# A change to a kernel

A Trainium2 kernel in raw Bass. Each change is traced through the code before it is run; then its result is given, and at the end why.

## The inputs

From the reference program:

~~~python
kernel_name = 'mk_audio_tower_d2_tok_audfeat256_r4_e47ce2'
~~~

The reference program's inputs, by name, type and shape:

~~~text
x: float32 [32, 512, 128]
L0_tok_kernel: float32 [3, 128, 64]
L0_tok_bias: float32 [64]
L0_tok_beta: float32 [64]
L0_tok_moving_mean: float32 [64]
L0_tok_moving_var: float32 [64]
L0_attn_Q: float32 [8, 32, 64]
L0_attn_K: float32 [8, 32, 64]
L0_attn_VO: float32 [8, 64, 64]
L0_ffn_W1: float32 [64, 256]
L0_ffn_b1: float32 [256]
L0_ffn_Wg: float32 [256, 8]
L0_ffn_bg: float32 [8]
L0_ffn_Wd: float32 [8, 256, 64]
L0_ffn_bd: float32 [8, 64]
L1_attn_Wq: float32 [64, 64]
L1_attn_Wk: float32 [64, 64]
L1_attn_Wv: float32 [64, 64]
L1_attn_Wo: float32 [64, 64]
L1_ffn_router_w1: float32 [64, 32]
L1_ffn_router_b1: float32 [32]
L1_ffn_router_w2: float32 [32, 6]
L1_ffn_router_b2: float32 [6]
L1_ffn_expert_w1: float32 [6, 64, 64]
L1_ffn_expert_b1: float32 [6, 64]
L1_ffn_expert_w2: float32 [6, 64, 64]
L1_ffn_expert_b2: float32 [6, 64]
L1_ffn_expert_w3: float32 [6, 64, 64]
L1_ffn_expert_b3: float32 [6, 64]
~~~

## The kernel

This version passes the check below. Parts that the changes do not touch are left out, as marked.

~~~python
import concourse.bass as bass
import concourse.mybir as mybir
from contextlib import ExitStack
F32 = mybir.dt.float32
F16 = mybir.dt.float16
BF16 = mybir.dt.bfloat16
I32 = mybir.dt.int32
ALU = mybir.AluOpType
ACT = mybir.ActivationFunctionType
AX = mybir.AxisListType.X
P = 128
B, T_IN, C_IN = 32, 512, 128
TAPS, D = 3, 64
T = T_IN - TAPS + 1
NB = T_IN // P
H0, R0 = 8, 32
PAIRS = H0 // 2
HID, E0 = 256, 8
HB = HID // P
E1, RH = 6, 32
EP = E1 // 2
SLOTS = H0 * NB
TAIL = T - (NB - 1) * P
XS, WS = 64.0, 256.0
ZS = 1.0 / 128.0
ONE = 512.0
LIN = XS * WS
LOGIT = LIN * ZS * XS
LN_EPS, BN_EPS = 1e-5, 1e-3
TINY = 1e-30
W_HID, W_Z, W_V, W_R, W_E = 0, HID, HID + D, HID + 2 * D, HID + 2 * D + RH
W_ALL = W_E + E1 * D
SEGMENTS = [(W_HID, W_Z), (W_Z, W_V), (W_V, W_R), (W_R, W_E), (W_E, W_ALL)]
SG_HID, SG_Z, SG_V, SG_R, SG_E = range(H0, H0 + 5)
N_SG = H0 + 5
R_D, R_3, R_G, R_L = 0, E0 * D, E0 * D + E1 * D, E0 * D + E1 * D + NB * E0
R_ALL = R_L + NB * E1
LAG = {"front": 0, "attn": 1, "mid": 2, "late": 3}
STEPS = B + max(LAG.values())
TURNS = [
# ... lines 41 to 59 left out
    (22, "mid", "y", 1), (22, "late", "e2", 1),
    (23, "front", "z", 1), (23, "attn", "shift", 7),
    (24, "mid", "y", 2),
    (25, "mid", "y", 3), (25, "late", "e2", 2),
    (26, "late", "o", 0),
    (27, "front", "z", 2), (27, "front", "shift", 0),
    (28, "late", "o", 1),
    (29, "late", "o", 2),
# ... lines 68 to 73 stand in the diff
Y_SLOTS = [slot for slot, _, what, _ in TURNS if what == "y"]
O_SLOTS = [slot for slot, _, what, _ in TURNS if what == "o"]
def begun(b):
# ... lines 77 to 80 left out
    def __init__(self, sem, per, unit=1):
        self.sem, self.per, self.unit = sem, per, unit
# ... lines 83 to 89 left out
class Chain:
    def __init__(self, sem, per):
        self.sem, self.per, self.n = sem, per, 0
    def link(self, eng, b, ins):
        ins.then_inc(self.sem, 1)
        self.n += 1
        eng.wait_ge(self.sem, b * self.per + self.n)
# ... lines 97 to 99 left out
def tower(nc, x, kern, bias, beta, mean, var, Q, K, VO, W1, b1, Wg, bg, Wd, bd, Wq, Wk, Wv, Wo,
          rw1, rb1, rw2, rb2, ew1, eb1, ew2, eb2, ew3, eb3, out):
    ctx = ExitStack()
    with ctx:
        def sb(name, shape, dt=F32):
            return ctx.enter_context(nc.sbuf_tensor(name, shape, dt))
        def ps(name):
            return ctx.enter_context(nc.psum_tensor(name, [P, 512], F32))
        def sem(name):
            return ctx.enter_context(nc.semaphore(name))
        def signal(name, per=1, unit=1):
            return Signal(sem(name), per, unit)
        q_dup = sb("q_dup", [R0, H0, 2, D])
        k_raw = sb("k_raw", [R0, H0, D])
        q_first = sb("q_first", [R0, H0, 2, 1])
        k_first = sb("k_first", [R0, H0, 1])
        wq_dup = sb("wq_dup", [D, 2, D])
        wv_dup = sb("wv_dup", [D, 2, D])
        wk_raw = sb("wk_raw", [D, D])
        wo_raw = sb("wo_raw", [D, D])
        wo_t = sb("wo_t", [D, D])
        w_raw = sb("w_raw", [P, W_ALL])
        w_nrm = sb("w_nrm", [P, W_ALL])
        a_nrm = sb("a_nrm", [P, H0, D])
        w_hi = sb("w_hi", [P, W_ALL], F16)
        w_lo = sb("w_lo", [P, W_ALL], F16)
        a_w = sb("a_w", [P, H0, 2, 2, D], F16)
        z_w = sb("z_w", [P, 2, 2, D], F16)
        amax = sb("amax", [P, N_SG])
        sigma = sb("sigma", [P, N_SG])
        rsigma = sb("rsigma", [P, N_SG])
        exp_scale = sb("exp_scale", [P, H0])
        hid_scale = sb("hid_scale", [P, 1])
        unscale = sb("unscale", [P, N_SG])
        rescale = sb("rescale", [P, N_SG])
        vo_w = sb("vo_w", [P, PAIRS, P])
        wd_w = sb("wd_w", [P, HB, E0 * D])
        wg_w = sb("wg_w", [P, HB, E0])
        b1_c = sb("b1_c", [P, HB])
        rw2_w = sb("rw2_w", [RH, E1])
        rb1_c = sb("rb1_c", [RH, 1])
        e2_w = sb("e2_w", [P, EP, P])
        e3_w = sb("e3_w", [P, EP, P])
        eb1_c = sb("eb1_c", [P, EP])
        eb2_c = sb("eb2_c", [P, EP])
        row = sb("row", [1, R_ALL])
        row_rest = sb("row_rest", [1, 2, R_ALL])
        row_part = sb("row_part", [1, 3, R_ALL], BF16)
        bias_rows = sb("bias_rows", [3, R_ALL], BF16)
        ones_rows = sb("ones_rows", [3, P], BF16)
        k_raw0 = sb("k_raw0", [P, TAPS, D])
        k_sign = sb("k_sign", [P, TAPS, D], BF16)
        bn_raw = sb("bn_raw", [P, 4, D])
        bn_inv = sb("bn_inv", [P, D])
        bn_exp = sb("bn_exp", [P, D])
# ... lines 155 to 160 stand in the diff
        row_no = sb("row_no", [P, NB], I32)
        row_scale = sb("row_scale", [P, NB])
        rank_i = sb("rank_i", [P, E0], I32)
        rank = sb("rank", [P, E0])
        minus_half = sb("minus_half", [P, NB])
        per_one = sb("per_one", [P, NB])
        vo_first = sb("vo_first", [P, PAIRS, D])
# ... lines 168 to 193 left out
        g_max, g_sum, g_inv, g_top = (sb(n, [P, NB]) for n in ("g_max", "g_sum", "g_inv", "g_top"))
        g_off, g_exp, g_key, g_hot, gate = (
# ... lines 196 to 207 left out
        r_off, r_exp, r_p, r_key, r_hot, r_rest, r_is2, r_key2, r_hot2, r_g1, r_g2, r_gate = (
            sb(n, [P, NB, E1]) for n in ("r_off", "r_exp", "r_p", "r_key", "r_hot", "r_rest", "r_is2",
# ... lines 210 to 212 left out
        o_tmp = [sb(f"o_tmp{i}", [P, E1, D]) for i in range(2)]
        out_sb = sb("out_sb", [P, NB, D])
        s_bank = [ps(f"s_bank{i}") for i in range(2)]
        m_bank = [ps(f"m_bank{i}") for i in range(2)]
# ... lines 217 to 231 stand in the diff
        rows_in = sem("rows_in")
        ready = sem("ready")
        x_loaded = signal("x_loaded", 1, 16)
        stored = signal("stored", 2, 16)
        sums_moved = signal("sums_moved", PAIRS, 16)
# ... lines 237 to 270 left out
        gate_exp = signal("gate_exp")
# ... lines 272 to 276 left out
        router_exp = signal("router_exp", 2)
# ... lines 278 to 328 left out
        def active(i, stage):
            return not isinstance(i, int) or 0 <= i - LAG[stage] < B
        def last_use(i, at):
            j, p = i, at
            while True:
                p -= 1
# ... lines 335 to 406 stand in the diff
                    if begun(b - 1):
                        sp.wait_ge(sums_ready.sem, sums_ready.at(b - 1))
                    sp.dma_start(sum_rows[2 * p:2 * p + 2, :], context[0:D + 1:D, p, :]).then_inc(sums_moved.sem, 16)
                if active(i, "front"):
                    b = i
                    if begun(b - 1):
                        sp.wait_ge(signs_ready.sem, signs_ready.at(b - 1))
                    sp.dma_start(x_in[:], x[b].rearrange("(n p) c -> p n c", p=P)).then_inc(x_loaded.sem, 16)
                if active(i, "mid"):
                    move_sums(i - LAG["mid"], PAIRS - 1)
                if active(i, "attn"):
                    for p in range(PAIRS - 1):
                        move_sums(i - LAG["attn"], p)
                if active(i, "late"):
                    b = i - LAG["late"]
                    sp.wait_ge(out_ready.sem, out_ready.at(b, NB - 1))
# ... lines 423 to 435 stand in the diff
                ins.then_inc(pool_setup, 1)
                n += 1
                pool.wait_ge(pool_setup, n)
            for t in (id32, id16, idb):
# ... lines 440 to 453 stand in the diff
                link(g.memset(t[:, :, 0:1], 1.0))
            link(g.memset(ln[0]["parts"][:, :, 0:1], ONE))
            link(g.memset(ln[0]["parts"][:, :, D:D + 1], 0.0))
# ... lines 457 to 465 stand in the diff
                                ALU.pow).then_inc(factor_ready[stage].sem, 1)
            def tree(chain, b, t, n_parts, last_in, last_out, last_sem):
# ... lines 468 to 475 left out
            def body(i, parity):
                for n in range(SLOTS):
                    for _, stage, what, k in turns_of(n):
                        if what == "z" and active(i, stage):
# ... lines 480 to 483 left out
                            g.tensor_tensor(z_t[k][:, 1, :], z_whole[k % 2][:], z_t[k][:, 0, :],
                                            ALU.subtract).then_inc(heads_lo_in.sem, 1)
                    h, t = divmod(n + M_AHEAD, NB)
                    if t == NB - 1:
                        b = i if h >= H0 else i - LAG["attn"]
                        h %= H0
                        if active(i, "attn" if b is not i else "front"):
                            pool.wait_ge(max_ready.sem, max_ready.at(b, NB * h + NB - 1))
                            g.tensor_tensor(shift[:, NB * h:NB * (h + 1)], neg_max[:, NB * h:NB * (h + 1)],
                                            per_one[:], ALU.mult).then_inc(shift_ready.sem, 1)
                    if active(i, "mid"):
# ... lines 495 to 499 left out
                        if n in Y_SLOTS:
                            t = Y_SLOTS.index(n)
                            pool.wait_ge(experts0_in.sem, experts0_in.at(b, t))
                            if t == 0:
# ... lines 504 to 516 stand in the diff
                            pool.wait_ge(experts1_in.sem, experts1_in.at(b, t))
                            if t == 0:
# ... lines 519 to 525 stand in the diff
                if active(i, "late"):
                    po_late.end()
            each_iteration(pool, body)
# ... lines 529 to 535 stand in the diff
                if what == "xq":
                    act.wait_ge(x_turned.sem, x_turned.at(b))
# ... lines 538 to 545 left out
                elif what == "xt2":
                    act.wait_ge(rows2_turned.sem, rows2_turned.at(b))
                    if begun(b - 1):
                        act.wait_ge(hidden_ready.sem, hidden_ready.at(b - 1, HB - 1))
# ... lines 550 to 583 left out
                elif what == "hid" and k == HB - 1:
                    if begun(b - 1):
                        act.wait_ge(experts0_ready.sem, experts0_ready.at(b - 1, NB - 1))
                    for m in range(HB):
                        act.wait_ge(hidden_ready.sem, hidden_ready.at(b, m))
                        a.activation(hid[:, m, :], g_bank[(at - (HB - 1 - m)) % G_BANKS][:], ACT.Gelu,
                                     bias=b1_c[:, m:m + 1], scale=hid_scale[:, 0:1]).then_inc(hidden_in.sem, 1)
                elif what == "rh":
# ... lines 592 to 594 left out
                    a.activation(r_hid[:], G[0:RH, :], ACT.Relu, bias=rb1_c[:, 0:1]).then_inc(router_hidden_in.sem, 1)
                elif what == "e1":
# ... lines 597 to 599 left out
                    a.activation(e1_t[:, k, :], G[:], ACT.Relu, bias=eb1_c[:, k:k + 1]).then_inc(layer1_in.sem, 1)
                elif what == "e2":
# ... lines 602 to 604 left out
                    a.activation(e2_t[:, k, :], G[:], ACT.Relu, bias=eb2_c[:, k:k + 1]).then_inc(layer2_in.sem, 1)
# ... lines 606 to 613 left out
            def store_context(b, p):
                act.wait_ge(contexts_ready.sem, contexts_ready.at(b, NB * p + NB - 1))
                if begun(b - 1):
                    act.wait_ge(attended.sem, attended.at(b - 1, NB - 1))
                if begun(b - 1):
                    act.wait_ge(sums_moved.sem, sums_moved.at(b - 1, p))
                a.activation(context[:, p, :], c_bank[:], ACT.Copy).then_inc(contexts_in.sem, 1)
            def body(i, parity):
                for n in range(SLOTS):
                    mine = turns_of(n)
                    for turn in mine[:1]:
                        if active(i, turn[1]):
                            store_turn(i, parity, *turn)
                    if n >= 1 and active(i, "attn"):
# ... lines 628 to 650 stand in the diff
            n_setup = 0
            def setup(ins):
                nonlocal n_setup
                ins.then_inc(dve_setup, 1)
                n_setup += 1
# ... lines 656 to 723 stand in the diff
                chain.link(dve, b, v.tensor_scalar(w["mu"][:], w["sum"][:], -1.0 / D, None, ALU.mult))
                chain.link(dve, b, v.tensor_tensor(w["d"][:], src[:], over(w["mu"][:, :, None], [P, NB, D]), ALU.add))
            def ln_var(chain, b, which):
                w = ln[which - 1]
                chain.link(dve, b, v.tensor_tensor(w["sq"][:], w["d"][:], w["d"][:], ALU.mult))
                chain.link(dve, b, v.reduce_sum(w["sum2"][:], w["sq"][:], axis=AX))
                v.tensor_scalar(w["var"][:], w["sum2"][:], 1.0 / (D * XS * XS), LN_EPS / (XS * XS),
                                ALU.mult, ALU.add).then_inc(var_ready[which].sem, 1)
            def ln_parts(chain, b, which, dst):
# ... lines 733 to 741 left out
                v.tensor_tensor(w["parts"][:, :, f_lo], dst[:, :, f], w["parts"][:, :, f],
                                ALU.subtract).then_inc(parts_ready[which].sem, 1)
            def ranked(n):
                return over(rank[:, None, 0:n], [P, NB, n])
            def store_turn(i, parity, at, stage, what, k):
                b = i - LAG[stage]
                G = g_bank[at % G_BANKS]
                if what == "zl":
                    dve.wait_ge(late_hi_in.sem, late_hi_in.at(b))
                    v.scalar_tensor_tensor(out=zl_t[:, 1, :], in0=G[:], scalar=ZS, in1=zl_t[:, 0, :],
                                           op0=ALU.mult, op1=ALU.subtract).then_inc(late_lo_in.sem, 1)
                elif what == "conv":
# ... lines 754 to 757 left out
                    v.tensor_tensor(h[:], G[:, 0:NB * D].rearrange("p (n d) -> p n d", n=NB),
                                    over(bn_scale[:, None, :], [P, NB, D]), ALU.mult).then_inc(conv_in.sem, 1)
                    dve.wait_ge(conv_in.sem, conv_in.at(b))
                    ve_front.link(dve, b, v.tensor_tensor(h[:], h[:], over(bn_shift[:, None, :], [P, NB, D]), ALU.add))
                elif what == "vo":
# ... lines 763 to 767 left out
                    v.tensor_tensor(vo_tmp[k % 2][:], G[:].rearrange("p (h d) -> p h d", h=H0),
                                    over(inv, [P, H0, D]), ALU.mult).then_inc(attended_in.sem, 1)
                elif what == "sums":
                    dve.wait_ge(sums_ready.sem, sums_ready.at(b))
                    v.reciprocal(row_inv[:], G[:, 0:SLOTS]).then_inc(sums_inverted.sem, 1)
                    dve.wait_ge(sums_inverted.sem, sums_inverted.at(b))
                elif what == "gate":
# ... lines 775 to 777 left out
                    v.tensor_tensor(g_off[:], logits, over(g_max[:, :, None], [P, NB, E0]),
                                    ALU.subtract).then_inc(gate_offsets.sem, 1)
                elif what == "y":
# ... lines 781 to 786 left out
                    v.tensor_tensor(y_tmp[k % 2][:], G[:].rearrange("p (e d) -> p e d", e=E0),
                                    over(gate[:, k, :, None], [P, E0, D]), ALU.mult).then_inc(experts0_in.sem, 1)
                elif what == "lg":
# ... lines 790 to 794 left out
                    v.scalar_tensor_tensor(out=att_t[:, k, k * P:512], in0=G[:, 0:wide], scalar=0.0,
                                           in1=causal[:, 0:wide], op0=ALU.max, op1=ALU.mult).then_inc(logits_in.sem, 1)
                elif what == "av":
                    dve.wait_ge(late_contexts.sem, late_contexts.at(b))
                    v.tensor_tensor(av_tmp[:], G[:, 0:NB * D].rearrange("p (n d) -> p n d", n=NB),
                                    over(row_scale[:, :, None], [P, NB, D]), ALU.mult).then_inc(late_contexts_in.sem, 1)
# ... lines 801 to 806 left out
                elif what == "rl":
# ... lines 808 to 810 left out
                    v.tensor_tensor(r_off[:], logits, over(r_max[:, :, None], [P, NB, E1]),
                                    ALU.subtract).then_inc(router_offsets.sem, 1)
                elif what == "o":
# ... lines 814 to 819 left out
                    v.tensor_tensor(o_tmp[k % 2][:], G[:, 0:E1 * D].rearrange("p (e d) -> p e d", e=E1),
                                    over(r_gate[:, k, :, None], [P, E1, D]), ALU.mult).then_inc(experts1_in.sem, 1)
            def finish_gate(b):
                def link(ins):
                    ve_mid.link(dve, b, ins)
                dve.wait_ge(gate_exp.sem, gate_exp.at(b))
# ... lines 826 to 830 left out
                v.tensor_tensor(gate[:], g_hot[:], over(g_inv[:, :, None], [P, NB, E0]), ALU.mult).then_inc(gate_ready.sem, 1)
            def route(b):
                def link(ins):
                    ve_late.link(dve, b, ins)
                dve.wait_ge(router_exp.sem, router_exp.at(b, 0))
# ... lines 836 to 842 left out
            def route_second(b):
                def link(ins):
                    ve_late.link(dve, b, ins)
# ... lines 846 to 850 left out
                v.tensor_tensor(r_gap[:], r_second[:], r_inv[:], ALU.subtract).then_inc(gap_ready.sem, 1)
            def finish_route(b):
                def link(ins):
                    ve_late.link(dve, b, ins)
                dve.wait_ge(router_exp.sem, router_exp.at(b, 1))
# ... lines 856 to 861 left out
            def body(i, parity):
                for n in range(SLOTS):
# ... lines 864 to 867 left out
                    m, b = (n + M_AHEAD) % SLOTS, i if n + M_AHEAD >= SLOTS else i - LAG["attn"]
                    if active(i, "front" if b is i else "attn"):
# ... lines 870 to 872 left out
                        v.tensor_reduce(neg_max[:, m:m + 1], m_bank[m % 2][:, 0:T], axis=AX, op=ALU.max,
                                        negate=True).then_inc(max_ready.sem, 1)
                    for turn in mine[2:]:
# ... lines 876 to 925 stand in the diff
                if active(i, "mid"):
# ... lines 927 to 933 stand in the diff
            def product(dst, pairs, start=True):
                for n, (lhs, rhs) in enumerate(pairs):
# ... lines 936 to 951 stand in the diff
                b = i - LAG[stage]
                G, read_out = g_bank[at % G_BANKS], last_use(i, at)
                blk = slice(k * P, (k + 1) * P)
                if what == "xq":
                    pe.wait_ge(signs_ready.sem, signs_ready.at(b))
                    pe.wait_ge(*read_out)
                    for n in range(NB):
                        last = t_.transpose(G[:].bitcast(BF16)[:, n * P:(n + 1) * P], x_sign[:, n, :], idb[:])
# ... lines 960 to 989 left out
                elif what == "sums":
                    pe.wait_ge(sums_moved.sem, sums_moved.at(b, PAIRS - 1))
# ... lines 992 to 996 left out
                elif what == "vo":
                    if k == 0:
                        pe.wait_ge(contexts_in.sem, contexts_in.at(b, PAIRS - 1))
# ... lines 1000 to 1009 left out
                elif what == "gate":
                    pe.wait_ge(hidden_in.sem, hidden_in.at(b, HB - 1))
# ... lines 1012 to 1109 left out
            def body(i, parity):
                for n in range(SLOTS):
# ... lines 1112 to 1123 left out
                    elif active(i, "attn"):
                        scores_max(i - 1, 1 - parity, n + M_AHEAD)
                    for x_ in mine[2:]:
                        if active(i, x_[1]):
                            turn(i, parity, *x_)
                    if n % 2 == 0:
                        p, j = divmod(n // 2 - 2, NB)
                        if p >= 0 and active(i, "attn"):
# ... lines 1132 to 1138 stand in the diff
        'L1_ffn_router_w1', 'L1_ffn_router_b1', 'L1_ffn_router_w2', 'L1_ffn_router_b2',
        'L1_ffn_expert_w1', 'L1_ffn_expert_b1', 'L1_ffn_expert_w2', 'L1_ffn_expert_b2',
        'L1_ffn_expert_w3', 'L1_ffn_expert_b3']
# ... lines 1142 to 1156 left out
~~~

## The check

Each version is built for the chip and then run in the instruction-level simulator with its race detector on. The run must end, and the outputs must be finite and agree with the reference within bounds. A version can fail by a data race, a semaphore race, a deadlock, NaN or inf, wrong values, a read of memory that it has not written, or a refusal by the build. The simulator fills memory that was never written with NaN and refuses most reads of bytes that still belong to an earlier tile.

## Change 1, to the kernel above

~~~diff
--- before.py
+++ after.py
@@ -68,6 +68,14 @@
     (30, "late", "o", 3),
     (31, "front", "z", 3), (31, "front", "shift", 1), (31, "mid", "xt3", 0),
 ]
+STEP_AT = {
+    "signs": 7, "centre1": 13, "var1": 14, "factor1": 14, "parts1": 15,
+    "centre2": 9, "var2": 10, "factor2": 11, "parts2": 12, "gate_exp": 18, "gate": 18,
+    "centre3": 27, "var3": 28, "factor3": 29, "parts3": 30,
+    "centre4": 11, "var4": 12, "factor4": 13, "parts4": 14,
+    "router_exp": 20, "route": 20, "second": 21, "second_exp": 22, "route_end": 23,
+    "store_context": 3,
+}
 G_BANKS = 3
 M_AHEAD = 10
 VO_SLOTS = [slot for slot, _, what, _ in TURNS if what == "vo"]
@@ -155,6 +163,9 @@
         bn_scale = sb("bn_scale", [P, D])
         bn_shift = sb("bn_shift", [P, D])
         id32 = sb("id32", [P, P])
+        ones32 = sb("ones32", [H0, P])
+        top = sb("top", [H0, 1])
+        peak = sb("peak", [H0, H0])
         id16 = sb("id16", [P, P], F16)
         idb = sb("idb", [P, P], BF16)
         causal = sb("causal", [P, 512])
@@ -217,15 +228,20 @@
         c_bank = ps("c_bank")
         g_bank = [ps(f"g_bank{i}") for i in range(G_BANKS)]
         zeroed = sem("zeroed")
+        front_weights_in = sem("front_weights_in")
         weights_in = sem("weights_in")
         consts_made = sem("consts_made")
         pool_setup = sem("pool_setup")
         dve_setup = sem("dve_setup")
         first_off = sem("first_off")
+        heads_folded = sem("heads_folded")
         folded = sem("folded")
         wo_ready = sem("wo_ready")
         amax_ready = sem("amax_ready")
+        amax_turned = sem("amax_turned")
+        peak_ready = sem("peak_ready")
         sigma_ready = sem("sigma_ready")
+        front_ready = sem("front_ready")
         bn_var = sem("bn_var")
         bn_pow = sem("bn_pow")
         rows_split = sem("rows_split")
@@ -335,72 +351,84 @@
                 if p < 0:
                     j, p = j - 1, p + len(TURNS)
                 if isinstance(j, int) and j < 0:
-                    return zeroed, 3
+                    return consts_made, 1
                 _, stage, what, k = TURNS[p]
                 if p % G_BANKS == at % G_BANKS and active(j, stage):
                     read = READ_OUT[what]
                     return read.sem, read.at(j - LAG[stage], k)
         def turns_of(n):
             return [(at, stage, what, k) for at, (slot, stage, what, k) in enumerate(TURNS) if slot == n]
-        def each_iteration(eng, body):
+        def each_iteration(eng, body, after_first=None, after_second=None):
             first = max(LAG.values()) + 1
             for i in range(first):
                 body(i, i % 2)
+                if i == 0 and after_first:
+                    after_first()
+                if i == 1 and after_second:
+                    after_second()
             with eng.Fori(first // 2, B // 2) as two:
                 body(two * 2, 0)
                 body(two * 2 + 1, 1)
             for i in range(B, STEPS):
                 body(i, i % 2)
-        LOADS = 5 + 12 + 3 + HB + 4 + 2 + 2 * NB + 12
+        FRONT_LOADS = 8
+        LOADS = 10 + 2 + HB + 4 + 2 + 2 * NB + 12
         block = ctx.enter_context(nc.Block())
         @block.sync
         def _(sp):
-            n = 0
             def load(dst, src):
                 nonlocal n
-                sp.dma_start(dst, src).then_inc(weights_in, 16)
+                sp.dma_start(dst, src).then_inc(arrived, 16)
                 n += 1
+            n, arrived = 0, front_weights_in
             with nc.allow_non_contiguous_dma(reason="weights, once"):
+                for c in range(2):
+                    load(q_dup[:, :, c, :], Q.rearrange("h r d -> r h d"))
+                load(k_raw[:], K.rearrange("h r d -> r h d"))
                 load(k_raw0[:], kern.rearrange("k c o -> c k o"))
                 for i, v in enumerate((bias, mean, var, beta)):
                     load(bn_raw[:, i, :], v.partition_broadcast(P))
-                for c in range(2):
-                    load(q_dup[:, :, c, :], Q.rearrange("h r d -> r h d"))
-                    load(wq_dup[:, c, :], Wq)
-                    load(wv_dup[:, c, :], Wv)
-                    half = w_raw[D * c:D * c + D, :]
-                    load(half[:, W_HID:W_Z], W1)
-                    load(half[:, W_R:W_E], rw1)
-                    load(half[:, W_E:W_ALL].rearrange("d (e h) -> d e h", e=E1),
-                         ew1.rearrange("e d h -> d e h"))
-                load(k_raw[:], K.rearrange("h r d -> r h d"))
-                load(wk_raw[:], Wk)
-                load(wo_raw[:], Wo)
-                for m in range(HB):
-                    load(wd_w[:, m, :].rearrange("j (e c) -> j e c", e=E0),
-                         Wd[:, m * P:(m + 1) * P, :].rearrange("e j c -> j e c"))
-                load(wg_w[:], Wg.rearrange("(m j) e -> j m e", m=HB))
-                load(b1_c[:], b1.rearrange("(m j) -> j m", m=HB))
-                load(rw2_w[:], rw2)
-                load(rb1_c[:], rb1.rearrange("(r o) -> r o", o=1))
-                load(row[:, R_D:R_3], bd.rearrange("(o e) c -> o (e c)", o=1))
-                load(row[:, R_3:R_G], eb3.rearrange("(o e) c -> o (e c)", o=1))
-                for t in range(NB):
-                    load(row[:, R_G + t * E0:R_G + (t + 1) * E0], bg.rearrange("(o e) -> o e", o=1))
-                    load(row[:, R_L + t * E1:R_L + (t + 1) * E1], rb2.rearrange("(o e) -> o e", o=1))
-                sp.wait_ge(zeroed, 3)
-                for c in range(2):
-                    half = slice(D * c, D * c + D)
-                    load(vo_w[half, :, half], VO.rearrange("(p s) d e -> s d p e", s=2)[c])
-                    load(vo_first[half, :, :], VO.rearrange("(p s) d e -> s d p e", s=2)[c, 0].partition_broadcast(D))
-                    load(e2_w[half, :, half], ew2.rearrange("(p s) d e -> s d p e", s=2)[c])
-                    load(e3_w[half, :, half], ew3.rearrange("(p s) d e -> s d p e", s=2)[c])
-                    load(eb1_c[half, :], eb1.rearrange("(p s) h -> s h p", s=2)[c])
-                    load(eb2_c[half, :], eb2.rearrange("(p s) h -> s h p", s=2)[c])
-            assert n == LOADS, n
-            sp.wait_ge(rows_split, 1)
-            for r in range(3):
-                sp.dma_start(bias_rows[r:r + 1, :], row_part[:, r, :]).then_inc(rows_in, 16)
+            assert n == FRONT_LOADS, n
+            def load_rest():
+                nonlocal n, arrived
+                n, arrived = 0, weights_in
+                with nc.allow_non_contiguous_dma(reason="weights, once"):
+                    load(wo_raw[:], Wo)
+                    load(wk_raw[:], Wk)
+                    for c in range(2):
+                        load(wq_dup[:, c, :], Wq)
+                        load(wv_dup[:, c, :], Wv)
+                        half = w_raw[D * c:D * c + D, :]
+                        load(half[:, W_HID:W_Z], W1)
+                        load(half[:, W_R:W_E], rw1)
+                        load(half[:, W_E:W_ALL].rearrange("d (e h) -> d e h", e=E1),
+                             ew1.rearrange("e d h -> d e h"))
+                    load(row[:, R_D:R_3], bd.rearrange("(o e) c -> o (e c)", o=1))
+                    load(row[:, R_3:R_G], eb3.rearrange("(o e) c -> o (e c)", o=1))
+                    for t in range(NB):
+                        load(row[:, R_G + t * E0:R_G + (t + 1) * E0], bg.rearrange("(o e) -> o e", o=1))
+                        load(row[:, R_L + t * E1:R_L + (t + 1) * E1], rb2.rearrange("(o e) -> o e", o=1))
+                    for m in range(HB):
+                        load(wd_w[:, m, :].rearrange("j (e c) -> j e c", e=E0),
+                             Wd[:, m * P:(m + 1) * P, :].rearrange("e j c -> j e c"))
+                    load(wg_w[:], Wg.rearrange("(m j) e -> j m e", m=HB))
+                    load(b1_c[:], b1.rearrange("(m j) -> j m", m=HB))
+                    load(rw2_w[:], rw2)
+                    load(rb1_c[:], rb1.rearrange("(r o) -> r o", o=1))
+                    sp.wait_ge(zeroed, 3)
+                    for c in range(2):
+                        half = slice(D * c, D * c + D)
+                        load(vo_w[half, :, half], VO.rearrange("(p s) d e -> s d p e", s=2)[c])
+                        load(vo_first[half, :, :], VO.rearrange("(p s) d e -> s d p e", s=2)[c, 0].partition_broadcast(D))
+                        load(e2_w[half, :, half], ew2.rearrange("(p s) d e -> s d p e", s=2)[c])
+                        load(e3_w[half, :, half], ew3.rearrange("(p s) d e -> s d p e", s=2)[c])
+                        load(eb1_c[half, :], eb1.rearrange("(p s) h -> s h p", s=2)[c])
+                        load(eb2_c[half, :], eb2.rearrange("(p s) h -> s h p", s=2)[c])
+                assert n == LOADS, n
+            def move_rows():
+                sp.wait_ge(rows_split, 1)
+                for r in range(3):
+                    sp.dma_start(bias_rows[r:r + 1, :], row_part[:, r, :]).then_inc(rows_in, 16)
             def body(i, parity):
                 def move_sums(b, p):
                     sp.wait_ge(contexts_in.sem, contexts_in.at(b, p))
@@ -423,13 +451,11 @@
                     sp.dma_start(out[b, 0:T - TAIL, :].rearrange("(n p) c -> p n c", p=P),
                                  out_sb[:, 0:NB - 1, :]).then_inc(stored.sem, 16)
                     sp.dma_start(out[b, T - TAIL:T, :], out_sb[0:TAIL, NB - 1, :]).then_inc(stored.sem, 16)
-            each_iteration(sp, body)
+            each_iteration(sp, body, after_first=load_rest, after_second=move_rows)
             sp.wait_ge(stored.sem, stored.at(B - 1, 1))
         @block.gpsimd
         def _(pool):
             g = nc.gpsimd
-            for t in (vo_w, e2_w, e3_w):
-                g.memset(t[:], 0.0).then_inc(zeroed, 1)
             n = 0
             def link(ins):
                 nonlocal n
@@ -440,14 +466,9 @@
                 link(g.memset(t[:], 0.0))
                 link(g.affine_select(out=t[:], in_=t[:], compare_op=ALU.not_equal, fill=1.0, base=0,
                                      pattern=[[-1, P]], channel_multiplier=1))
-            link(g.memset(causal[:], 1.0))
-            link(g.affine_select(out=causal[:], in_=causal[:], compare_op=ALU.is_ge, fill=0.0, base=0,
-                                 pattern=[[1, 512]], channel_multiplier=-1))
-            link(g.iota(row_no[:], pattern=[[P, NB]], base=0, channel_multiplier=1))
-            link(g.iota(rank_i[:], pattern=[[-1, E0]], base=E0, channel_multiplier=0))
             link(g.memset(minus_half[:], -0.5))
             link(g.memset(bn_exp[:], -0.5))
-            link(g.memset(ones_rows[:], 1.0))
+            link(g.memset(ones32[:], 1.0))
             link(g.memset(xq_t[:, T_IN:], 0.0))
             link(g.memset(per_one[:], 1.0 / ONE))
             for t in xn1:
@@ -457,9 +478,14 @@
             g.memset(xq_t[:, 0:T_IN], 0.0).then_inc(consts_made, 1)
             pool.wait_ge(bn_var, 1)
             g.tensor_tensor(bn_inv[:], bn_raw[:, 2, :], bn_exp[:], ALU.pow).then_inc(bn_pow, 1)
-            pool.wait_ge(amax_ready, 1)
-            g.partition_all_reduce(sigma[:], amax[:], P, bass.bass_isa.ReduceOp.max).then_inc(sigma_ready, 1)
-            pool.wait_ge(ready, 1)
+            for t in (vo_w, e2_w, e3_w):
+                g.memset(t[:], 0.0).then_inc(zeroed, 1)
+            link(g.memset(causal[:], 1.0))
+            link(g.affine_select(out=causal[:], in_=causal[:], compare_op=ALU.is_ge, fill=0.0, base=0,
+                                 pattern=[[1, 512]], channel_multiplier=-1))
+            link(g.iota(row_no[:], pattern=[[P, NB]], base=0, channel_multiplier=1))
+            link(g.iota(rank_i[:], pattern=[[-1, E0]], base=E0, channel_multiplier=0))
+            g.memset(ones_rows[:], 1.0).then_inc(consts_made, 1)
             def inverse_root(stage, i, b):
                 pool.wait_ge(var_ready[stage].sem, var_ready[stage].at(b))
                 g.tensor_tensor(ln[stage - 1]["r"][:], ln[stage - 1]["var"][:], minus_half[:],
@@ -504,13 +530,13 @@
                                 if begun(b - 1):
                                     pool.wait_ge(h3_ready.sem, h3_ready.at(b - 1))
                             tree(po_mid, b, y_tmp[t % 2], 8, h1[:, t], h2[:, t], h2_ready.sem)
-                        if n == 11:
+                        if n == STEP_AT["factor2"]:
                             inverse_root(2, i, b)
-                        if n == 29:
+                        if n == STEP_AT["factor3"]:
                             inverse_root(3, i, b)
                     if active(i, "late"):
                         b = i - LAG["late"]
-                        if n == 13:
+                        if n == STEP_AT["factor4"]:
                             inverse_root(4, i, b)
                         if n in O_SLOTS:
                             t = O_SLOTS.index(n)
@@ -519,7 +545,7 @@
                                 if begun(b - 1):
                                     pool.wait_ge(stored.sem, stored.at(b - 1, 1))
                             tree(po_late, b, o_tmp[t % 2], 6, h3[:, t], out_sb[:, t], out_ready.sem)
-                    if active(i, "front") and n == 14:
+                    if active(i, "front") and n == STEP_AT["factor1"]:
                         inverse_root(1, i, i)
                 if active(i, "mid"):
                     po_mid.end()
@@ -529,7 +555,7 @@
         @block.scalar
         def _(act):
             a = nc.scalar
-            act.wait_ge(ready, 1)
+            act.wait_ge(front_ready, 1)
             def store_turn(i, parity, at, stage, what, k):
                 b = i - LAG[stage]
                 G = g_bank[at % G_BANKS]
@@ -628,23 +654,23 @@
                         exp(i - 1, n - 1)
                     if n == 0 and active(i, "mid"):
                         exp(i - 2, SLOTS - 1)
+                    if n % 8 == STEP_AT["store_context"] and n >= 8 and active(i, "attn"):
+                        store_context(i - 1, n // 8 - 1)
+                    if n == STEP_AT["store_context"] and active(i, "mid"):
+                        store_context(i - 2, PAIRS - 1)
                     for turn in mine[1:]:
                         if active(i, turn[1]):
                             store_turn(i, parity, *turn)
-                    if n in (11, 19, 27) and active(i, "attn"):
-                        store_context(i - 1, n // 8 - 1)
-                    if n == 3 and active(i, "mid"):
-                        store_context(i - 2, PAIRS - 1)
-                    if n == 18 and active(i, "mid"):
+                    if n == STEP_AT["gate_exp"] and active(i, "mid"):
                         act.wait_ge(gate_offsets.sem, gate_offsets.at(i - 2))
                         a.activation(g_exp[:], g_off[:], ACT.Exp).then_inc(gate_exp.sem, 1)
-                    if n == 20 and active(i, "late"):
+                    if n == STEP_AT["router_exp"] and active(i, "late"):
                         act.wait_ge(router_offsets.sem, router_offsets.at(i - 3))
                         a.activation(r_exp[:], r_off[:], ACT.Exp).then_inc(router_exp.sem, 1)
-                    if n == 22 and active(i, "late"):
+                    if n == STEP_AT["second_exp"] and active(i, "late"):
                         act.wait_ge(gap_ready.sem, gap_ready.at(i - 3))
                         a.activation(r_e2[:], r_gap[:], ACT.Exp).then_inc(router_exp.sem, 1)
-            each_iteration(act, body)
+            each_iteration(act, body, after_second=lambda: act.wait_ge(ready, 1))
         @block.vector
         def _(dve):
             v = nc.vector
@@ -656,68 +682,83 @@
                 dve.wait_ge(dve_setup, n_setup)
             def over(ap, shape):
                 return ap.broadcast_to(shape)
-            dve.wait_ge(weights_in, 16 * LOADS)
+            def largest(columns):
+                nonlocal n_peaks
+                n_peaks += 1
+                n = columns.stop - columns.start
+                dve.wait_ge(amax_turned, n_peaks)
+                setup(v.reduce_max(top[0:n], c_bank[0:n, 0:P], axis=AX))
+                v.tensor_tensor(peak[0:n, 0:n], id32[0:n, 0:n], over(top[0:n], [n, n]), ALU.mult).then_inc(peak_ready, 1)
+                dve.wait_ge(sigma_ready, n_peaks)
+                setup(v.tensor_scalar(sigma[:, columns], c_bank[:, P:P + n], TINY, None, ALU.max))
+                setup(v.reciprocal(rsigma[:, columns], sigma[:, columns]))
+                setup(v.tensor_scalar(rsigma[:, columns], rsigma[:, columns], WS, None, ALU.mult))
+            n_peaks = 0
+            dve.wait_ge(front_weights_in, 16 * FRONT_LOADS)
             dve.wait_ge(consts_made, 1)
             setup(v.tensor_copy(q_first[:], q_dup[:, :, :, 0:1]))
             setup(v.tensor_copy(k_first[:], k_raw[:, :, 0:1]))
             setup(v.tensor_tensor(q_dup[:], q_dup[:], over(q_first[:], [R0, H0, 2, D]), ALU.subtract))
-            for c in range(2):
-                half = slice(D * c, D * c + D)
-                setup(v.tensor_tensor(vo_w[half, :, half], vo_w[half, :, half], vo_first[half, :, :], ALU.subtract))
             v.tensor_tensor(k_raw[:], k_raw[:], over(k_first[:], [R0, H0, D]), ALU.subtract).then_inc(first_off, 1)
             v.tensor_scalar(bn_raw[:, 2, :], bn_raw[:, 2, :], BN_EPS, None, ALU.add).then_inc(bn_var, 1)
             setup(v.tensor_tensor(bn_raw[:, 0, :], bn_raw[:, 0, :], bn_raw[:, 1, :], ALU.subtract))
             setup(v.tensor_scalar(k_sign[:], k_raw0[:], 0.0, 0.5, ALU.is_ge, ALU.subtract))
+            heads = s_bank[0][:].rearrange("p (h d) -> p h d", h=H0)
+            dve.wait_ge(heads_folded, 1)
+            v.tensor_reduce(amax[:, 0:H0], heads, axis=AX, op=ALU.max,
+                            apply_absolute_value=True).then_inc(amax_ready, 1)
             dve.wait_ge(bn_pow, 1)
             setup(v.tensor_scalar(bn_scale[:], bn_inv[:], 4.0, None, ALU.mult))
             setup(v.tensor_tensor(bn_shift[:], bn_raw[:, 0, :], bn_inv[:], ALU.mult))
             setup(v.tensor_tensor(bn_shift[:], bn_shift[:], bn_raw[:, 3, :], ALU.add))
-            setup(v.tensor_copy(row_part[:, 0, :], row[:]))
-            setup(v.tensor_tensor(row_rest[:, 0, :], row[:], row_part[:, 0, :], ALU.subtract))
-            setup(v.tensor_copy(row_part[:, 1, :], row_rest[:, 0, :]))
-            setup(v.tensor_tensor(row_rest[:, 1, :], row_rest[:, 0, :], row_part[:, 1, :], ALU.subtract))
-            v.tensor_copy(row_part[:, 2, :], row_rest[:, 1, :]).then_inc(rows_split, 1)
-            dve.wait_ge(folded, 1)
-            v.tensor_copy(wo_t[:], g_bank[0][0:D, 0:D]).then_inc(wo_ready, 1)
-            dve.wait_ge(folded, 2)
-            setup(v.tensor_copy(w_raw[:, W_Z:W_R], s_bank[1][:, 0:2 * D]))
-            for s, (lo, hi) in enumerate(SEGMENTS):
-                setup(v.tensor_reduce(amax[:, H0 + s:H0 + s + 1], w_raw[:, lo:hi], axis=AX, op=ALU.max,
-                                      apply_absolute_value=True))
-            heads = s_bank[0][:].rearrange("p (h d) -> p h d", h=H0)
-            v.tensor_reduce(amax[:, 0:H0], heads, axis=AX, op=ALU.max,
-                            apply_absolute_value=True).then_inc(amax_ready, 1)
-            dve.wait_ge(sigma_ready, 1)
-            setup(v.tensor_scalar(sigma[:], sigma[:], TINY, None, ALU.max))
-            setup(v.reciprocal(rsigma[:], sigma[:]))
-            setup(v.tensor_scalar(unscale[:], sigma[:], 1.0 / LIN, None, ALU.mult))
-            setup(v.tensor_scalar(rescale[:], rsigma[:], LIN, None, ALU.mult))
+            largest(slice(0, H0))
             setup(v.tensor_scalar(exp_scale[:], sigma[:, 0:H0], 1.0 / (LOGIT * D ** 0.5), None, ALU.mult))
-            setup(v.tensor_copy(hid_scale[:], unscale[:, SG_HID:SG_HID + 1]))
-            setup(v.tensor_scalar(rsigma[:], rsigma[:], WS, None, ALU.mult))
             setup(v.tensor_tensor(a_nrm[:], heads, over(rsigma[:, 0:H0, None], [P, H0, D]), ALU.mult))
-            for s, (lo, hi) in enumerate(SEGMENTS):
-                setup(v.tensor_scalar(w_nrm[:, lo:hi], w_raw[:, lo:hi], rsigma[:, H0 + s:H0 + s + 1], None, ALU.mult))
-            setup(v.tensor_copy(w_hi[:], w_nrm[:]))
-            setup(v.tensor_tensor(w_lo[:], w_nrm[:], w_hi[:], ALU.subtract))
             for c in range(2):
                 setup(v.tensor_copy(a_w[:, :, 0, c, :], a_nrm[:]))
-                setup(v.tensor_tensor(a_w[:, :, 1, c, :], a_nrm[:], a_w[:, :, 0, c, :], ALU.subtract))
-                setup(v.tensor_copy(z_w[:, 0, c, :], w_hi[:, W_Z:W_V]))
-                setup(v.tensor_copy(z_w[:, 1, c, :], w_lo[:, W_Z:W_V]))
-            setup(v.tensor_scalar(vo_w[:], vo_w[:], 1.0 / XS, None, ALU.mult))
-            setup(v.tensor_scalar(rb1_c[:], rb1_c[:], rescale[0:RH, SG_R:SG_R + 1], None, ALU.mult))
-            setup(v.tensor_scalar(rw2_w[:], rw2_w[:], unscale[0:RH, SG_R:SG_R + 1], None, ALU.mult))
-            setup(v.tensor_scalar(eb1_c[:], eb1_c[:], rescale[:, SG_E:SG_E + 1], None, ALU.mult))
-            setup(v.tensor_scalar(e2_w[:], e2_w[:], unscale[:, SG_E:SG_E + 1], None, ALU.mult))
-            setup(v.tensor_copy(row_scale[:], row_no[:]))
-            setup(v.tensor_scalar(row_scale[:], row_scale[:], 1.0, None, ALU.max))
-            setup(v.reciprocal(row_scale[:], row_scale[:]))
-            setup(v.tensor_scalar(row_scale[:], row_scale[:], sigma[:, SG_Z:SG_Z + 1], 1.0 / LOGIT, ALU.mult, ALU.mult))
-            setup(v.tensor_scalar(row_scale[:], row_scale[:], unscale[:, SG_V:SG_V + 1], None, ALU.mult))
-            setup(v.tensor_copy(rank[:], rank_i[:]))
-            dve.wait_ge(rows_in, 48)
-            v.tensor_copy(g_max[:], row_scale[:]).then_inc(ready, 1)
+                last = v.tensor_tensor(a_w[:, :, 1, c, :], a_nrm[:], a_w[:, :, 0, c, :], ALU.subtract)
+            last.then_inc(front_ready, 1)
+            def setup_rest():
+                dve.wait_ge(weights_in, 16 * LOADS)
+                dve.wait_ge(consts_made, 2)
+                setup(v.tensor_copy(row_part[:, 0, :], row[:]))
+                setup(v.tensor_tensor(row_rest[:, 0, :], row[:], row_part[:, 0, :], ALU.subtract))
+                setup(v.tensor_copy(row_part[:, 1, :], row_rest[:, 0, :]))
+                setup(v.tensor_tensor(row_rest[:, 1, :], row_rest[:, 0, :], row_part[:, 1, :], ALU.subtract))
+                v.tensor_copy(row_part[:, 2, :], row_rest[:, 1, :]).then_inc(rows_split, 1)
+                dve.wait_ge(folded, 1)
+                v.tensor_copy(wo_t[:], c_bank[0:D, 0:D]).then_inc(wo_ready, 1)
+                dve.wait_ge(folded, 2)
+                setup(v.tensor_copy(w_raw[:, W_Z:W_R], c_bank[:, 2 * P:3 * P]))
+                for s, (lo, hi) in enumerate(SEGMENTS):
+                    last = v.tensor_reduce(amax[:, H0 + s:H0 + s + 1], w_raw[:, lo:hi], axis=AX, op=ALU.max,
+                                           apply_absolute_value=True)
+                last.then_inc(amax_ready, 1)
+                for c in range(2):
+                    half = slice(D * c, D * c + D)
+                    setup(v.tensor_tensor(vo_w[half, :, half], vo_w[half, :, half], vo_first[half, :, :], ALU.subtract))
+                setup(v.tensor_scalar(vo_w[:], vo_w[:], 1.0 / XS, None, ALU.mult))
+                largest(slice(H0, N_SG))
+                for s, (lo, hi) in enumerate(SEGMENTS):
+                    setup(v.tensor_scalar(w_nrm[:, lo:hi], w_raw[:, lo:hi], rsigma[:, H0 + s:H0 + s + 1], None, ALU.mult))
+                setup(v.tensor_copy(w_hi[:], w_nrm[:]))
+                setup(v.tensor_tensor(w_lo[:], w_nrm[:], w_hi[:], ALU.subtract))
+                for c in range(2):
+                    v.tensor_copy(z_w[:, 0, c, :], w_hi[:, W_Z:W_V])
+                    v.tensor_copy(z_w[:, 1, c, :], w_lo[:, W_Z:W_V])
+                setup(v.tensor_scalar(unscale[:], sigma[:], 1.0 / LIN, None, ALU.mult))
+                setup(v.tensor_scalar(rescale[:], rsigma[:], LIN / WS, None, ALU.mult))
+                v.tensor_copy(hid_scale[:], unscale[:, SG_HID:SG_HID + 1])
+                v.tensor_scalar(rb1_c[:], rb1_c[:], rescale[0:RH, SG_R:SG_R + 1], None, ALU.mult)
+                v.tensor_scalar(rw2_w[:], rw2_w[:], unscale[0:RH, SG_R:SG_R + 1], None, ALU.mult)
+                v.tensor_scalar(eb1_c[:], eb1_c[:], rescale[:, SG_E:SG_E + 1], None, ALU.mult)
+                v.tensor_scalar(e2_w[:], e2_w[:], unscale[:, SG_E:SG_E + 1], None, ALU.mult)
+                setup(v.tensor_copy(row_scale[:], row_no[:]))
+                setup(v.tensor_scalar(row_scale[:], row_scale[:], 1.0, None, ALU.max))
+                setup(v.reciprocal(row_scale[:], row_scale[:]))
+                setup(v.tensor_scalar(row_scale[:], row_scale[:], sigma[:, SG_Z:SG_Z + 1], 1.0 / LOGIT, ALU.mult, ALU.mult))
+                setup(v.tensor_scalar(row_scale[:], row_scale[:], unscale[:, SG_V:SG_V + 1], None, ALU.mult))
+                v.tensor_copy(rank[:], rank_i[:]).then_inc(ready, 1)
             def ln_centre(chain, b, which, src):
                 w = ln[which - 1]
                 chain.link(dve, b, v.reduce_sum(w["sum"][:], src[:], axis=AX))
@@ -876,50 +917,50 @@
                         if active(i, turn[1]):
                             store_turn(i, parity, *turn)
                     if active(i, "front"):
-                        if n == 7:
+                        if n == STEP_AT["signs"]:
                             dve.wait_ge(x_loaded.sem, x_loaded.at(i))
                             if begun(i - 1):
                                 dve.wait_ge(x_turned.sem, x_turned.at(i - 1))
                             v.tensor_scalar(x_sign[:], x_in[:], 0.0, 0.5, ALU.is_ge, ALU.subtract).then_inc(signs_ready.sem, 1)
-                        if n == 13:
+                        if n == STEP_AT["centre1"]:
                             ln_centre(ve_front, i, 1, h0[parity])
-                        if n == 14:
+                        if n == STEP_AT["var1"]:
                             ln_var(ve_front, i, 1)
-                        if n == 15:
+                        if n == STEP_AT["parts1"]:
                             if begun(i - 2):
                                 dve.wait_ge(contexts_ready.sem, contexts_ready.at(i - 2, SLOTS // 2 - 1))
                             ln_parts(ve_front, i, 1, xn1[parity])
                     if active(i, "mid"):
                         b = i - LAG["mid"]
-                        if n == 9:
+                        if n == STEP_AT["centre2"]:
                             dve.wait_ge(h1_ready.sem, h1_ready.at(b, NB - 1))
                             ln_centre(ve_mid, b, 2, h1)
-                        if n == 10:
+                        if n == STEP_AT["var2"]:
                             ln_var(ve_mid, b, 2)
-                        if n == 12:
+                        if n == STEP_AT["parts2"]:
                             ln_parts(ve_mid, b, 2, xn_other[0])
-                        if n == 18:
+                        if n == STEP_AT["gate"]:
                             finish_gate(b)
-                        if n == 27:
+                        if n == STEP_AT["centre3"]:
                             dve.wait_ge(h2_ready.sem, h2_ready.at(b, NB - 1))
                             ln_centre(ve_mid, b, 3, h2)
-                        if n == 28:
+                        if n == STEP_AT["var3"]:
                             ln_var(ve_mid, b, 3)
-                        if n == 30:
+                        if n == STEP_AT["parts3"]:
                             ln_parts(ve_mid, b, 3, xn_other[1])
                     if active(i, "late"):
                         b = i - LAG["late"]
-                        if n == 11:
+                        if n == STEP_AT["centre4"]:
                             ln_centre(ve_late, b, 4, h3)
-                        if n == 12:
+                        if n == STEP_AT["var4"]:
                             ln_var(ve_late, b, 4)
-                        if n == 14:
+                        if n == STEP_AT["parts4"]:
                             ln_parts(ve_late, b, 4, xn_other[2])
-                        if n == 20:
+                        if n == STEP_AT["route"]:
                             route(b)
-                        if n == 21:
+                        if n == STEP_AT["second"]:
                             route_second(b)
-                        if n == 23:
+                        if n == STEP_AT["route_end"]:
                             finish_route(b)
                 if active(i, "front"):
                     ve_front.end()
@@ -927,7 +968,7 @@
                     ve_mid.end()
                 if active(i, "late"):
                     ve_late.end()
-            each_iteration(dve, body)
+            each_iteration(dve, body, after_first=setup_rest, after_second=lambda: dve.wait_ge(ready, 1))
         @block.tensor
         def _(pe):
             t_ = nc.tensor
@@ -936,16 +977,35 @@
                     last = t_.matmul(dst, lhs, rhs, start=start and n == 0, stop=n == len(pairs) - 1,
                                      skip_group_check=True)
                 return last
-            pe.wait_ge(weights_in, 16 * LOADS)
+            def largest(columns):
+                nonlocal n_peaks
+                n_peaks += 1
+                n = columns.stop - columns.start
+                pe.wait_ge(amax_ready, n_peaks)
+                t_.transpose(c_bank[0:n, 0:P], amax[:, columns], id32[:]).then_inc(amax_turned, 1)
+                pe.wait_ge(peak_ready, n_peaks)
+                product(c_bank[:, P:P + n], [(ones32[0:n, :], peak[0:n, 0:n])]).then_inc(sigma_ready, 1)
+            n_peaks = 0
+            pe.wait_ge(front_weights_in, 16 * FRONT_LOADS)
             pe.wait_ge(consts_made, 1)
-            t_.transpose(g_bank[0][0:D, 0:D], wo_raw[:], id32[0:D, 0:D]).then_inc(folded, 1)
             pe.wait_ge(first_off, 1)
             for h in range(H0):
-                product(s_bank[0][:, h * D:(h + 1) * D], [(q_dup[:, h, :, :].rearrange("r c d -> r (c d)"), k_raw[:, h, :])])
-            product(s_bank[1][:, 0:D], [(wq_dup[:].rearrange("c s d -> c (s d)"), wk_raw[:])])
-            pe.wait_ge(wo_ready, 1)
-            product(s_bank[1][:, D:2 * D], [(wv_dup[:].rearrange("c s d -> c (s d)"), wo_t[:])]).then_inc(folded, 1)
-            pe.wait_ge(ready, 1)
+                last = product(s_bank[0][:, h * D:(h + 1) * D],
+                               [(q_dup[:, h, :, :].rearrange("r c d -> r (c d)"), k_raw[:, h, :])])
+            last.then_inc(heads_folded, 1)
+            largest(slice(0, H0))
+            pe.wait_ge(front_ready, 1)
+            def setup_rest():
+                pe.wait_ge(weights_in, 16 * LOADS)
+                t_.transpose(c_bank[0:D, 0:D], wo_raw[:], id32[0:D, 0:D]).then_inc(folded, 1)
+                product(c_bank[:, 2 * P:2 * P + D], [(wq_dup[:].rearrange("c s d -> c (s d)"), wk_raw[:])])
+                pe.wait_ge(wo_ready, 1)
+                product(c_bank[:, 2 * P + D:3 * P],
+                        [(wv_dup[:].rearrange("c s d -> c (s d)"), wo_t[:])]).then_inc(folded, 1)
+                largest(slice(H0, N_SG))
+            def weights_ready():
+                pe.wait_ge(ready, 1)
+                pe.wait_ge(rows_in, 48)
             def stacked(lo, hi, xt, lhs=True):
                 return [(w[:, lo:hi], xt) if lhs else (xt, w[:, lo:hi]) for w in (w_hi, w_lo)]
             def turn(i, parity, at, stage, what, k):
@@ -1132,7 +1192,7 @@
                             contexts(i - 1, 1 - parity, p, j)
                         if p < 0 and active(i, "mid"):
                             contexts(i - 2, parity, PAIRS - 1, j)
-            each_iteration(pe, body)
+            each_iteration(pe, body, after_first=setup_rest, after_second=weights_ready)
 _INS = ['x', 'L0_tok_kernel', 'L0_tok_bias', 'L0_tok_beta', 'L0_tok_moving_mean', 'L0_tok_moving_var',
         'L0_attn_Q', 'L0_attn_K', 'L0_attn_VO', 'L0_ffn_W1', 'L0_ffn_b1', 'L0_ffn_Wg', 'L0_ffn_bg',
         'L0_ffn_Wd', 'L0_ffn_bd', 'L1_attn_Wq', 'L1_attn_Wk', 'L1_attn_Wv', 'L1_attn_Wo',
~~~

### Trace

1. The hunks, in order.
- `STEP_AT` names slot numbers; the values equal the old literals (7, 13, 14, 14, 15, 9, 10, 11, 12, 18, 18, 27 to 30, 11 to 14, 20 to 23, 3).
- New SBUF tiles: `ones32` [8,128], `top` [8,1], `peak` [8,8].
- New semaphores: `front_weights_in`, `heads_folded`, `amax_turned`, `peak_ready`, `front_ready`.
- `last_use` falls back to `consts_made, 1`; `each_iteration` gains two hooks; loads split into 8 front loads and `LOADS`.
- SP: `load_rest` after iteration 0, `move_rows` after iteration 1.
- Pool: the `zeroed` memsets, `causal`, iotas and `ones_rows` move behind `bn_pow`; `partition_all_reduce` and the wait on `ready` go; a second `consts_made` increment comes.
- Pool, ACT, DVE bodies use `STEP_AT`; ACT moves `store_context` ahead of `mine[1:]` and waits on `front_ready`, later on `ready`.
- DVE and PE: `largest` through `c_bank`, setup split into a front part and `setup_rest`.

2. Load counts. Front: 2 + 1 + 1 + 4 = 8 = `FRONT_LOADS`. Rest: 2 (Wo, Wk) + 10 + 2 (row) + 8 + 2 (wd_w) + 4 + 12 = 40, and `LOADS` = 10+2+2+4+2+8+12 = 40. Both asserts hold. Readers wait for the full 128 and 640. `nonlocal n` resolves to the `n` assigned in the enclosing function. `n % 8 == 3 and n >= 8` gives 11, 19, 27, as before.

3. Deadlock in the hooks? SP iteration 0 issues the x[0] load and then `load_rest`, which waits `zeroed` 3. Pool reaches those memsets after `bn_var`, which DVE raises after the front loads. PE `setup_rest` waits `weights_in` 640, available without iteration 1. `move_rows` comes after SP body(1), which has `move_sums(0, p)` waiting on `contexts_in`, i.e. attention in iteration 1. `rows_in` 48 is awaited only by PE after its body(1). DVE's `ready` no longer depends on `rows_in`. Attention in iteration 1 therefore does not need `move_rows`, and no cycle forms.

4. The handshake in `largest`, first call (n = 8). PE waits `amax_ready` 1, transposes into `c_bank[0:8, 0:128]`, raises `amax_turned`. DVE waits, reduces with `setup`, multiplies into `peak`, raises `peak_ready`. PE writes `c_bank[:, 128:136]` after that wait, which follows the DVE read. DVE waits `sigma_ready` 1 before reading. Every bank access alternates through a semaphore. The result per column is the max over partitions, broadcast by a ones matmul, which matches the removed all-reduce. Operands are fp32 at partition 0; `id32` and `ones32` are linked on Pool before `consts_made` 1.

5. `s_bank[0]` hand-over. DVE reads `heads` into `a_nrm` under `setup`, then raises `front_ready`; PE and ACT wait for it before iteration 0. `g_bank` is no longer written in setup, so the `consts_made, 1` fallback guards nothing that setup reads.

6. `c_bank` in `setup_rest`, which is new use of that bank. PE issues, in order:
- `t_.transpose(c_bank[0:D, 0:D], wo_raw[:], ...).then_inc(folded, 1)`
- `product(c_bank[:, 2 * P:2 * P + D], [(wq_dup..., wk_raw[:])])`, with no wait in front of it
- `pe.wait_ge(wo_ready, 1)`
- the second product into columns 320 to 383, raising `folded` to 2.

DVE does `dve.wait_ge(folded, 1)` and then `v.tensor_copy(wo_t[:], c_bank[0:D, 0:D]).then_inc(wo_ready, 1)`.

Is the Wq·Wk matmul ordered against that copy? `folded` reaches 1 when the transpose completes; it says nothing of the following matmul. The matmul is issued before the wait on `wo_ready`, so it is not after the copy either. The copy reads partitions 0 to 63, columns 0 to 63; the matmul writes partitions 0 to 127, columns 256 to 319. `c_bank` is [128, 512] fp32, 2048 bytes a partition, one bank. Quadrants 0 and 1 of that bank are touched by both, with no semaphore between them. In the old code the transpose sat in `g_bank[0]` and this matmul wrote `s_bank[1]`, so the pair was in different banks. The Trainium skill, "PSUM — Partial Sum Buffer", states that a TensorE write and a VectorE read on one bank and quadrant collide even at disjoint columns, and that guarding must go by bank rather than address. This pair is an unordered bank conflict. Whether the two overlap in time depends on DVE having finished its five row instructions, but no wait orders them on any schedule.

7. The rest of `setup_rest` on `c_bank`. DVE waits `folded` 2, copies columns 256 to 383 under `setup`, and only later raises `amax_ready` 2, which PE awaits before its second transpose. That transpose is ordered. The second `largest` (n = 5) repeats step 4 with counts of 2. After `sigma_ready` 2, DVE reads `c_bank[:, 128:133]`; PE goes on to body(1), where `contexts` later writes `c_bank`. The waits of `contexts` are left out, so an order is possible but not shown.

8. Same-engine neighbours on DVE. The five segment reduces write disjoint `amax` columns, and only the last increments `amax_ready`; PE's transpose reads all five columns, so four writes carry no increment of their own. The Trainium skill, "PSUM — Partial Sum Buffer", calls the VectorE queue strict FIFO, so the increment of the last reduce covers the four before it. The same holds for `a_w[:, :, 1, 0, :]`, followed by a `setup` wait on the next copy, and for `z_w`, `hid_scale`, `rb1_c`, `e2_w`, which are followed by waited `setup` instructions before `ready`. The `amax[:, 0:H0]` reduce follows `heads_folded`.

9. Values. `rsigma` now holds 256/sigma, and `rescale` = `rsigma` × LIN/WS = LIN/sigma, unchanged. `unscale` and `rescale` read all 13 columns after both calls have written them. The dropped `g_max` write is rewritten in the gate turn, whose lines are left out.

10. Removed waits. Pool no longer waits `ready`; its printed body reads `per_one`, `minus_half` and signalled data, all made earlier. ACT reads `b1_c` and `hid_scale` in mid, after `act.wait_ge(ready, 1)`. Front turns "z" and "shift" in iteration 0 run before `setup_rest`; whether they read only `a_w` or also `z_w` and `w_hi` is in lines left out. `consts_made` takes two increments, both on Pool, with many linked waits between them, and DVE waits for 2 before `row_no` and `rank_i`.

11. Weighing. Counts agree, no cycle appears, the operands are legal and the scaling is preserved. The one fault shown wholly by printed lines is step 6: the PE write into `c_bank[:, 256:320]` and the DVE read of `c_bank[0:64, 0:64]` share a bank and two quadrants with nothing ordering them, just after iteration 0. It ranks above the weaker exposure of step 7. The version is expected to fail there as a PSUM bank conflict, with some chance that the detector judges by bytes or by actual overlap and lets it through.

Verdict before the run: it fails with a data race (chance of passing: 27 in 100).

### Result

The version failed with a data race.

~~~text
PsumBankConflict: PSUM bank conflict (core 0): DVE READ(c_bank) and the earlier PE WRITE(c_bank) both use PSUM bank 4, partitions 0-31, and nothing orders them: the earlier instruction is PE instruction #58 and engine DVE is only synchronized with PE instructions through #57.
Prior Instruction I-5490 :  PE Matmult out=[dt.float32@c_bank_set+256:[[512, 128], [1, 64]]] in=[dt.float32@wk_raw_set:[[64, 64], [1, 64]], dt.float32@wq_dup_set:[[128, 64], [1, 128]]] start_tensor_calc=True stop_tensor_calc=True tile_size=(64, 128) tile_position=(0, 0) 
Current Instruction I-3291 : DVE TensorCopy wait:S[folded]>=1 out=[dt.float32@wo_t_set:[[64, 64], [1, 64]]] in=[dt.float32@c_bank_set:[[512, 64], [1, 64]]]  update:S[wo_ready]++1
~~~

## Trying a fix

Step 6 found it: PE instruction #58, the matmul into `c_bank` from column 256, is beyond the #57 that `folded` >= 1 covers for the DVE copy into `wo_t`. The matmul has to follow `wo_ready`, raised by that copy; moving the existing wait keeps every count.

~~~diff
--- before.py
+++ after.py
@@ -999,6 +999,6 @@
                 pe.wait_ge(weights_in, 16 * LOADS)
                 t_.transpose(c_bank[0:D, 0:D], wo_raw[:], id32[0:D, 0:D]).then_inc(folded, 1)
+                pe.wait_ge(wo_ready, 1)
                 product(c_bank[:, 2 * P:2 * P + D], [(wq_dup[:].rearrange("c s d -> c (s d)"), wk_raw[:])])
-                pe.wait_ge(wo_ready, 1)
                 product(c_bank[:, 2 * P + D:3 * P],
                         [(wv_dup[:].rearrange("c s d -> c (s d)"), wo_t[:])]).then_inc(folded, 1)
~~~

Both products into `c_bank` now follow the copy, and DVE reads their columns only after `folded` 2, raised by the second. No cycle arises, since the copy needs only `folded` 1 from the transpose, and no count changes. The remaining risk is a fault hidden behind this one: the last `c_bank` read of the second `largest` against `contexts` in iteration 1, likely ordered through `max_ready`, or a front turn in left-out lines that reads constants now made later. Chance of passing: 86 in 100.

The patched version passed the check.

The run confirms that nothing else in the patched version stops the check; it was not run on a chip. The patch cures the fault. It keeps the rest of the change, and it rules out the forbidden overlap in `c_bank`. The forecast's likely order through `max_ready`, and its worry over a front turn, rest on left-out lines; the pass turned up no fault there.

## Why change 1 failed

The rule comes from the Trainium skill, "PSUM — Partial Sum Buffer": two engines may not use one bank and quadrant at the same time, whatever the columns, so their accesses need an order. Before the change the transpose went to `g_bank[0]` and this matmul to `s_bank[1]`, and the separate banks protected the pair. A chip is exposed too: by the same page an overlap raises a collision error and mostly gives the reader wrong data, here `wo_t`.

The trace in hindsight. Step 6 decided it. Step 8 reads the code correctly: the subtract into `a_w[:, :, 1, 0, :]` has no increment of its own and is followed by the `setup` wait on the c = 1 copy. Step 3's "no cycle" and steps 7, 9 and 10 rested in part on left-out lines. Step 11's doubt is settled: the detector judges by bank and order, not bytes or overlap. The patched version keeps the `contexts` reuse of `c_bank` in step 7 and the front turns of step 10; the simulator accepts them, which settles nothing for the chip.

To carry over. When setup results that lived in separate PSUM tensors are packed into columns of one bank, list each matmul and transpose into that bank and check that semaphores order it against every VectorE or ScalarE read or write of the same bank and quadrant, including a matmul issued right after the instruction that signals the other engine.
